# Start-up of the patch embedding: first image unit and token weights loaded, split into high and low parts, and multiplied in three pieces

A Trainium2 kernel in raw Bass, reviewed for correctness before it was run.

## The reference

~~~python
import numpy as np
import jax
import jax.numpy as jnp
def _softmax(x, axis=-1):
    return jax.nn.softmax(x, axis=axis)
def _gelu(x):
    return jax.nn.gelu(x, approximate=True)
def _silu(x):
    return jax.nn.silu(x)
def _sigmoid(x):
    return jax.nn.sigmoid(x)
def _layernorm(x, axis=-1, eps=1e-05):
    m = jnp.mean(x, axis=axis, keepdims=True)
    v = jnp.var(x, axis=axis, keepdims=True)
    return (x - m) / jnp.sqrt(v + eps)
def _scatter_add(tgt, idx, src, axis=0):
    return tgt.at[idx].add(src)
def _segment_sum(src, seg, n):
    return jax.ops.segment_sum(src, seg, n)
kernel_name = 'mk_early_fusion_d1_tok_img1024_r4_94a5b7'
def setup_inputs(seed: int=0):
    np.random.seed(seed)
    _w = jnp.asarray
    def _rec_inputs():
        import jax
        import jax.numpy as jnp
        _rk = jax.random.key(seed)
        x = -0.00016672 + 0.999947 * jax.random.normal(jax.random.fold_in(_rk, 1), (64, 3, 96, 96), jnp.float32)
        txt = 0.00180885 + 1.15405 * jax.random.normal(jax.random.fold_in(_rk, 2), (64, 77, 256), jnp.float32)
        return (x, txt)
    x, txt = _rec_inputs()
    def _L0_tok_setup():
        import jax, jax.numpy as jnp
        import numpy as np
        PATCH = 16
        def _patchify(x, p):
            B, C, H, W = x.shape
            nh, nw = (H // p, W // p)
            x = x.reshape(B, C, nh, p, nw, p)
            x = x.transpose(0, 2, 4, 1, 3, 5)
            return x.reshape(B, nh * nw, C * p * p)
        key = jax.random.key(seed)
        k1, k2, k3, k4, k5 = jax.random.split(key, 5)
        B, C, H = (64, 3, 96)
        d_model = 256
        p = PATCH
        num_patches = (H // p) ** 2
        in_dim = p * p * C
        x = jax.random.normal(k1, (B, C, H, H), dtype=jnp.float32)
        bound = 1.0 / np.sqrt(in_dim)
        W = jax.random.uniform(k2, (d_model, in_dim), dtype=jnp.float32, minval=-bound, maxval=bound)
        b = jax.random.uniform(k3, (d_model,), dtype=jnp.float32, minval=-bound, maxval=bound)
        cls_token = jax.random.normal(k4, (1, 1, d_model), dtype=jnp.float32)
        pos_enc = jax.random.normal(k5, (1, num_patches + 1, d_model), dtype=jnp.float32)
        return {'x': x, 'W': W, 'b': b, 'cls_token': cls_token, 'pos_enc': pos_enc}
    _L0_tok_all = _L0_tok_setup()
    _L0_tok_in = {k: v for k, v in _L0_tok_all.items() if k in ('W', 'b', 'cls_token', 'pos_enc')}
    del _L0_tok_all
    def _L0_attn_setup():
        import jax, jax.numpy as jnp
        import numpy as np
        B, S, E, H = (4, 1024, 256, 16)
        D = E // H
        def _xavier(key, out_f, in_f):
            lim = float(np.sqrt(6.0 / (in_f + out_f)))
            return jax.random.uniform(key, (out_f, in_f), jnp.float32, -lim, lim)
        def _feature_map(t):
            return jax.nn.elu(t) + 1.0
        key = jax.random.key(seed)
        ks = jax.random.split(key, 9)
        x = jax.random.normal(ks[0], (B, S, E), jnp.float32)
        Wq = _xavier(ks[1], E, E)
        Wk = _xavier(ks[2], E, E)
        Wv = _xavier(ks[3], E, E)
        Wo = _xavier(ks[4], E, E)
        bq = jnp.zeros((E,), jnp.float32)
        bk = jnp.zeros((E,), jnp.float32)
        bv = jnp.zeros((E,), jnp.float32)
        bo = jnp.zeros((E,), jnp.float32)
        return {'x': x, 'Wq': Wq, 'bq': bq, 'Wk': Wk, 'bk': bk, 'Wv': Wv, 'bv': bv, 'Wo': Wo, 'bo': bo}
    _L0_attn_all = _L0_attn_setup()
    _L0_attn_in = {k: v for k, v in _L0_attn_all.items() if k in ('Wq', 'bq', 'Wk', 'bk', 'Wv', 'bv', 'Wo', 'bo')}
    del _L0_attn_all
    def _L0_ffn_setup():
        import jax, jax.numpy as jnp
        import numpy as np
        B, S, H, I, E = (2, 1024, 256, 128, 8)
        key = jax.random.key(seed)
        ks = jax.random.split(key, 5)
        scale_h = 1.0 / np.sqrt(H)
        scale_i = 1.0 / np.sqrt(I)
        return {'hidden_states': jax.random.normal(ks[0], (B, S, H), dtype=jnp.float32), 'gate_w': jax.random.normal(ks[1], (E, H), dtype=jnp.float32) * scale_h, 'w_gate': jax.random.normal(ks[2], (E, I, H), dtype=jnp.float32) * scale_h, 'w_up': jax.random.normal(ks[3], (E, I, H), dtype=jnp.float32) * scale_h, 'w_down': jax.random.normal(ks[4], (E, H, I), dtype=jnp.float32) * scale_i}
    _L0_ffn_all = _L0_ffn_setup()
    _L0_ffn_in = {k: v for k, v in _L0_ffn_all.items() if k in ('gate_w', 'w_gate', 'w_up', 'w_down')}
    del _L0_ffn_all
    return {'x': x, 'txt': txt, 'L0_tok_W': _L0_tok_in['W'], 'L0_tok_b': _L0_tok_in['b'], 'L0_tok_cls_token': _L0_tok_in['cls_token'], 'L0_tok_pos_enc': _L0_tok_in['pos_enc'], 'L0_attn_Wq': _L0_attn_in['Wq'], 'L0_attn_bq': _L0_attn_in['bq'], 'L0_attn_Wk': _L0_attn_in['Wk'], 'L0_attn_bk': _L0_attn_in['bk'], 'L0_attn_Wv': _L0_attn_in['Wv'], 'L0_attn_bv': _L0_attn_in['bv'], 'L0_attn_Wo': _L0_attn_in['Wo'], 'L0_attn_bo': _L0_attn_in['bo'], 'L0_ffn_gate_w': _L0_ffn_in['gate_w'], 'L0_ffn_w_gate': _L0_ffn_in['w_gate'], 'L0_ffn_w_up': _L0_ffn_in['w_up'], 'L0_ffn_w_down': _L0_ffn_in['w_down']}
def reference(x, txt, L0_tok_W, L0_tok_b, L0_tok_cls_token, L0_tok_pos_enc, L0_attn_Wq, L0_attn_bq, L0_attn_Wk, L0_attn_bk, L0_attn_Wv, L0_attn_bv, L0_attn_Wo, L0_attn_bo, L0_ffn_gate_w, L0_ffn_w_gate, L0_ffn_w_up, L0_ffn_w_down):
    import jax
    import jax.numpy as jnp
    def _L0_tok_ref(x, W, b, cls_token, pos_enc):
        import jax, jax.numpy as jnp
        import numpy as np
        PATCH = 16
        def _patchify(x, p):
            B, C, H, W = x.shape
            nh, nw = (H // p, W // p)
            x = x.reshape(B, C, nh, p, nw, p)
            x = x.transpose(0, 2, 4, 1, 3, 5)
            return x.reshape(B, nh * nw, C * p * p)
        B = x.shape[0]
        patches = _patchify(x, PATCH)
        proj = jnp.einsum('bnf,df->bnd', patches, W) + b
        cls = jnp.broadcast_to(cls_token, (B, 1, cls_token.shape[-1]))
        out = jnp.concatenate([cls, proj], axis=1) + pos_enc
        return out
    def _L0_attn_ref(x, Wq, bq, Wk, bk, Wv, bv, Wo, bo):
        import jax, jax.numpy as jnp
        import numpy as np
        B, S, E, H = (4, 1024, 256, 16)
        D = E // H
        def _xavier(key, out_f, in_f):
            lim = float(np.sqrt(6.0 / (in_f + out_f)))
            return jax.random.uniform(key, (out_f, in_f), jnp.float32, -lim, lim)
        def _feature_map(t):
            return jax.nn.elu(t) + 1.0
        b, s, _ = x.shape
        Q = (x @ Wq.T + bq).reshape(b, s, H, D)
        K = (x @ Wk.T + bk).reshape(b, s, H, D)
        V = (x @ Wv.T + bv).reshape(b, s, H, D)
        Q = _feature_map(Q)
        K = _feature_map(K)
        KV = jnp.einsum('bshd,bshe->bhde', K, V)
        K_sum = K.sum(axis=1)
        Z = 1.0 / (jnp.einsum('bshd,bhd->bsh', Q, K_sum) + 1e-06)
        out = jnp.einsum('bshd,bhde,bsh->bshe', Q, KV, Z)
        out = out.reshape(b, s, E)
        out = out @ Wo.T + bo
        return out
    def _L0_ffn_ref(hidden_states, gate_w, w_gate, w_up, w_down):
        import jax, jax.numpy as jnp
        import numpy as np
        B, S, H, I, E = (2, 1024, 256, 128, 8)
        b, s, h = hidden_states.shape
        x = hidden_states.reshape(-1, h)
        logits = x @ gate_w.T
        top_v = jnp.max(logits, axis=-1)
        sel = jnp.argmax(logits, axis=-1)
        rw = jax.nn.sigmoid(top_v)
        out = jnp.zeros_like(x)
        n_exp = gate_w.shape[0]
        for e in range(n_exp):
            mask = (sel == e).astype(x.dtype)
            xs = x * (rw * mask)[:, None]
            g = xs @ w_gate[e].T
            u = xs @ w_up[e].T
            out = out + u * jax.nn.silu(g) @ w_down[e].T
        return out.reshape(b, s, h)
    h = _L0_tok_ref(x, L0_tok_W, L0_tok_b, L0_tok_cls_token, L0_tok_pos_enc)
    h = jnp.concatenate([h, txt], axis=1)
    h = h + _L0_attn_ref(_layernorm(h, axis=-1), L0_attn_Wq, L0_attn_bq, L0_attn_Wk, L0_attn_bk, L0_attn_Wv, L0_attn_bv, L0_attn_Wo, L0_attn_bo)
    h = h + _L0_ffn_ref(_layernorm(h, axis=-1), L0_ffn_gate_w, L0_ffn_w_gate, L0_ffn_w_up, L0_ffn_w_down)
    return h
_drawn_inputs = setup_inputs
def setup_inputs(seed=0):
    import zlib
    import numpy as np
    out = dict(_drawn_inputs(seed))
    spreads = {'L0_attn_bq': (0.0, 2.0),
     'L0_attn_bk': (0.0, 2.0),
     'L0_attn_bv': (0.0, 0.1),
     'L0_attn_bo': (0.0, 0.1)}
    factors = {}
    for name, (base, spread) in spreads.items():
        noise = np.random.default_rng([zlib.crc32(name.encode()), seed]).standard_normal(out[name].shape)
        drawn = base * np.exp(spread * noise) if base else spread * noise
        out[name] = jnp.asarray(drawn.astype(out[name].dtype))
    for name, factor in factors.items():
        out[name] = (out[name] * factor).astype(out[name].dtype)
    return out
~~~

## The kernel before

This version passed the check below.

Parts that the change does not touch are left out, as marked.

~~~python
from contextlib import ExitStack
import numpy as np
import concourse.bass as bass
from concourse import mybir
F32 = mybir.dt.float32
F32R = mybir.dt.float32r
BF16 = mybir.dt.bfloat16
I32 = mybir.dt.int32
U32 = mybir.dt.uint32
ALU = mybir.AluOpType
ACT = mybir.ActivationFunctionType
AX_X = mybir.AxisListType.X
P = 128
IMAGES = 64
PAIRS = IMAGES // 2
PATCHES = 36
CLS_AT = PATCHES
TXT = 77
TOK = PATCHES + 1 + TXT
TOKENS = IMAGES * TOK
D = 256
KC = D // P
FEAT = 768
FC = FEAT // P
HEADS = 16
DH = D // HEADS
HPC = P // DH
KVW = P + HPC
EXPERTS = 8
INNER = 128
REGION = TOKENS + P
ROW = D + 4
MEAN, GAIN, ID = D, D + 1, D + 2
QW = 256
PT = IMAGES * PATCHES // P
POS_TILES = 9
SEL_W = P + PATCHES + 1
POS_N, POS_LOW = PATCHES + 3, 64
POS_K = POS_LOW + 48
TILES = (TOKENS + EXPERTS * (P - 1)) // P
NO_TOKEN = 1 << 20
EARLY_PAIRS = 23
EARLY_TILES = 32
LATE_TILES = TILES - EARLY_TILES
ENDS_W = 2 * EXPERTS + 1
assert EARLY_TILES <= (EARLY_PAIRS * 2 * TOK - EXPERTS * (P - 1)) // P and EARLY_TILES == LATE_TILES
LN_EPS = 1e-5
Z_EPS = 1e-6
CONSTS = {
# ... lines 50 to 53 left out
CONST_W = sum(w for _, w in CONSTS.values())
SLOT_W = EARLY_TILES * EXPERTS + EARLY_TILES
ROW_SETS = [range(0, 1), range(1, 2), range(2, 3), range(3, 4), range(4, 6), *(range(n, min(n + 3, 32)) for n in range(6, 32, 3))]
KGW = D + EXPERTS
RANK_AT, EARLY_AT = KC * KVW, 320
SOLO = 24
BIAS_O, BIAS_K, BIAS_V, BIAS_W = 0, KGW, 2 * KGW, 2 * KGW + D
BIAS_ROWS, BIAS_ONE, BIAS_R = (0, 64, 96), 32, 112
X_RING = 3
class Turn:
# ... lines 64 to 72 left out
    def within(self, count):
        return not self.fixed or 0 <= self.n < count
    def upto(self, back=0, per=1):
        return per * (self.n - back + 1)
    def slot(self, ring):
        return self.c % ring
    def rounds(self, ring, back=0):
        return self.m * (self.unroll // ring) + (self.c - back) // ring + 1
def build(nc, x, txt, w_tok, pos, wq, bq, wkgv, wo, wo_rows, bias, bv, bo_col, wgu, wdown, ids, consts, slots, out):
    scratch = nc.dram_tensor("sorted_rows", (EXPERTS * REGION + P, ROW), F32, kind="Internal").ap()
    with ExitStack() as ctx:
        def sb(name, shape, dt=F32, at=ctx):
            return at.enter_context(nc.sbuf_tensor(name, shape, dt))
        def parts(name, shape, at=ctx):
            return sb(name + "_hi", shape, F32R, at), sb(name + "_lo", shape, F32R, at)
        def ps(name, shape):
            return ctx.enter_context(nc.psum_tensor(name, shape, F32))
        def sem(name):
            return ctx.enter_context(nc.semaphore(name))
# ... lines 92 to 142 left out
        with ExitStack() as room:
            xp_hi, xp_lo = parts("xp", [P, X_RING, FC, P], room)
            posb = sb("posb", [P, POS_TILES, D], at=room)
            pos_s = sb("pos_s", [POS_K, SEL_W + D], at=room)
            pos_r = sb("pos_r", [POS_K, SEL_W + D], F32R, room)
            w_tok_hi, w_tok_lo = parts("w_tok", [P, FC, D], room)
            bias_s = sb("bias_s", [BIAS_R, BIAS_W], at=room)
            bo_s = sb("bo_s", [P, KC, BIAS_R], at=room)
# ... lines 151 to 188 left out
        X_UNIT = FC * P
        sizes = [4 * X_UNIT, FC * D, KC * (KGW + D), KC * D, KC * KGW, KC * D]
        starts = [sum(sizes[:n]) for n in range(len(sizes) + 1)]
        assert starts[-1] <= staging.shape[1]
        x_in, w_tok_raw, wkgv_raw, wq_raw, wo_raw, wo_rows_s = (staging[:, a:b] for a, b in zip(starts, starts[1:]))
        gate_c = wkgv_raw.rearrange("p (k w) -> p k w", k=KC)[:, :, D:KGW]
        wo_gate = wo_raw.rearrange("p (k w) -> p k w", k=KC)[:, :, D:]
        GU, DOWN = KC * 2 * INNER, D
# ... lines 197 to 203 left out
        def turn_a_bank(t):
            return (b_w if t.n < SOLO or t.n % 2 == 0 else b_att)[:, 0, 0:P]
        def down_bank(t):
            return (b_w if t.n < SOLO or t.n % 2 == 0 else b_att)[:, 1, 0:D]
        def had_bank(t):
            return t.n if t.n <= SOLO else t.n - 1
        gate_mean, wo_gates, bo_gate = b_v[:, 0:EXPERTS], b_v[:, EXPERTS:3 * EXPERTS], b_v[0:BIAS_R, 3 * EXPERTS:4 * EXPERTS]
        def turn_attn_bank(p):
            return b_t if p < PAIRS - 1 else b_att[:, 0, :]
        def out_banks(p):
            return b_w if p < PAIRS - 1 else b_att
        def v_by_pe(p):
            return 9 <= p <= 20 or p >= 26
        def rank_bank(p):
            return b_att[0:TOK, int(p == PAIRS - 3), RANK_AT:RANK_AT + 2 * EXPERTS]
        early_held, early_ends = b_att[0:EXPERTS, 0, EARLY_AT:EARLY_AT + 1], b_att[0:1, 0, EARLY_AT:EARLY_AT + ENDS_W]
        early_before = b_att[0:EXPERTS, 0, EARLY_AT + 32:EARLY_AT + 33]
        region_ends, region_end = b_att[0:1, 1, RANK_AT:RANK_AT + EXPERTS], b_att[0:EXPERTS, 1, EARLY_AT:EARLY_AT + 1]
        tile_ends = b_att[0:1, 1, EARLY_AT + 32:EARLY_AT + 32 + ENDS_W]
        def b_tile(banks, t, width, start=0):
            return banks[t.slot(2)][:, start:start + width]
        s_const = sem("s_const")
        s_tokw = sem("s_tokw")
        s_tokw2 = sem("s_tokw2")
        s_small = sem("s_small")
        s_weights = sem("s_weights")
        s_expert_w = [sem(f"s_expert_w{e}") for e in range(EXPERTS)]
        s_prep = sem("s_prep")
        s_cls_rows = sem("s_cls_rows")
        s_pos = sem("s_pos")
        pos_split = sem("pos_split")
        pos_done = sem("pos_done")
        posb_ready = sem("posb_ready")
        weight_hi = sem("weight_hi")
        s_posb = sem("s_posb")
        w_hi = sem("w_hi")
        w_lo = sem("w_lo")
        weight_step = sem("weight_step")
        x_loaded = [sem(f"x_loaded{k}") for k in range(4)]
        x_hi_ready = sem("x_hi_ready")
        x_lo_ready = sem("x_lo_ready")
        unit_done = sem("unit_done")
        patches_ready = sem("patches_ready")
# ... lines 247 to 313 left out
        actT_hi_ready = sem("actT_hi_ready")
        actT_lo_ready = sem("actT_lo_ready")
        down_done = sem("down_done")
        result_ready = sem("result_ready")
        early_pe = sem("early_pe")
        early_chain = sem("early_chain")
        early_ready = sem("early_ready")
        stored = [sem(f"stored{k}") for k in range(4)]
        SMALL_DMAS, WEIGHT_DMAS = 2, 5
        CONST_DMAS = 3
        EXPERT_LOAD = 16
        DRAIN_B, STEPS_B = 5, range(5, TILES + 3)
        GU_STEPS, DOWN_STEPS = (8, 9, 11, 12, 14, 15, 17, 18), (10, 13, 16, 19)
        def ahead(eng, value):
            return value if isinstance(value, int) else eng.to_reg(value)
        def straight(steps, step):
            for i in steps:
                step(Turn(0, i))
        def zero_tails(eng, experts):
            eng.wait_ge(table_ready, 1)
            tail = [eng.alloc_register(f"tail{e}") for e in experts]
            eng.reg_load(tail, tail_at[0:1, experts[0]:experts[-1] + 1])
            for register in tail:
                at = eng.snap(register, min_val=0, max_val=EXPERTS * REGION - P)
                eng.dma_start(scratch[bass.ds(at, P), :], tail_rows[:]).then_inc(tail_zeroed, 16)
        def units(eng, unit, order):
            for what in order:
                if what == "steady":
                    with eng.Fori(1, PT // 4) as m:
                        for c in range(4):
                            unit(Turn(m, c))
                elif isinstance(what, int):
                    unit(Turn(0, what))
                else:
                    what()
        def row_pieces(pairs):
# ... lines 350 to 362 left out
        def _(sp):
            def load_unit(u):
                k = u.slot(4)
                if u.had(4):
                    sp.wait_ge(x_lo_ready, u.upto(4))
                sp.dma_start(x_in[:, k * X_UNIT:(k + 1) * X_UNIT], x[bass.ds(u.n, 1)]).then_inc(x_loaded[k], 16)
            def load_text(n):
                p = Turn(0, n)
                if p.had(2):
                    sp.wait_ge(mv1_ready, p.upto(2))
                sp.dma_start(rows_all[CLS_AT + 1:TOK, 2 * n:2 * n + 2, 0:D],
                             txt[:, 2 * n:2 * n + 2]).then_inc(s_in[p.slot(2)], 16)
            def patch_rows(k):
                for image, t, first, end in row_pieces(ROW_SETS[k]):
                    at = first - image * PATCHES
                    sp.wait_ge(patches_ready, t + 1)
                    sp.dma_start(rows_all[at:at + end - first, image, 0:D],
                                 patch_out[first - t * P:end - t * P, t]).then_inc(patch_in[k], 16)
            def load_expert(e):
                at, end = e * (GU + DOWN), (e + 1) * (GU + DOWN)
                sp.wait_ge(h2_ready, (end - 1) // (2 * ROW) + 1)
                sp.dma_start(expert_raw[:, at:at + GU], wgu[:, e * GU:(e + 1) * GU]).then_inc(s_expert_w[e], 16)
                sp.dma_start(expert_raw[:, at + GU:end], wdown[:, e * DOWN:(e + 1) * DOWN]).then_inc(s_expert_w[e], 16)
            def cls_rows(n):
                half = slice(n * IMAGES // 2, (n + 1) * IMAGES // 2)
                sp.dma_start(rows_all[CLS_AT:CLS_AT + 1, half, 0:D],
                             cls_row[:].rearrange("p (a d) -> p a d", a=1).to_broadcast([1, IMAGES // 2, D])
                             ).then_inc(s_cls_rows, 16)
            W_HALF = FC // 2 * D
            sp.dma_start(pos_s[:], pos).then_inc(s_pos, 16)
            sp.dma_start(w_tok_raw[:, 0:W_HALF], w_tok[:, 0:W_HALF]).then_inc(s_tokw, 16)
            load_unit(Turn(0, 0))
            sp.dma_start(w_tok_raw[:, W_HALF:], w_tok[:, W_HALF:]).then_inc(s_tokw2, 16)
            load_unit(Turn(0, 1))
            for n in (2, 3):
                load_unit(Turn(0, n))
            sp.dma_start(con_s[:], consts).then_inc(s_const, 16)
            sp.dma_start(ids_s[:], ids).then_inc(s_const, 16)
            sp.dma_start(slots_s[:], slots).then_inc(s_const, 16)
            sp.dma_start(bq_s[:], bq).then_inc(s_small, 16)
            sp.dma_start(bv_s[:], bv).then_inc(s_small, 16)
            load_unit(Turn(0, 4))
            sp.dma_start(wkgv_raw, wkgv).then_inc(s_weights, 16)
            load_unit(Turn(0, 5))
            sp.dma_start(wo_rows_s, wo_rows).then_inc(s_weights, 16)
            sp.dma_start(bo_s[:], bo_col).then_inc(s_weights, 16)
            load_unit(Turn(0, 6))
            sp.dma_start(wo_raw, wo).then_inc(s_weights, 16)
            load_unit(Turn(0, 7))
            sp.dma_start(wq_raw, wq).then_inc(s_weights, 16)
            sp.wait_ge(posb_ready, 6)
            cls_rows(0)
            load_unit(Turn(0, 8))
            load_unit(Turn(0, 9))
            load_unit(Turn(0, 10))
            patch_rows(0)
            load_text(0)
            load_unit(Turn(0, 11))
            patch_rows(1)
            load_text(1)
            load_unit(Turn(0, 12))
            load_unit(Turn(0, 13))
            patch_rows(2)
            load_unit(Turn(0, 14))
            load_unit(Turn(0, 15))
            patch_rows(3)
            load_unit(Turn(0, 16))
            load_unit(Turn(0, 17))
            load_text(2)
            load_text(3)
            patch_rows(4)
            load_text(4)
            patch_rows(5)
            load_text(5)
            sp.wait_ge(w_lo, 2)
            sp.wait_ge(x_lo_ready, PT)
            sp.wait_ge(weight_step, 3)
            sp.wait_ge(gate_pe, 2)
            cls_rows(1)
            for n in range(6, PAIRS):
                if n < len(ROW_SETS):
                    patch_rows(n)
                if n in GU_STEPS:
                    load_expert(GU_STEPS.index(n))
                load_text(n)
            start = [sp.alloc_register(f"start{k}") for k in range(4)]
            def load_tile(t):
                k = t.slot(4)
                if t.had(4):
                    sp.wait_ge(row_loaded[k], 16 * t.rounds(4, 4))
                if k == 0:
                    sp.reg_load(start, slot_row[0:1, t.n:t.n + 4])
# ... lines 455 to 477 left out
        def _(pool):
            G = nc.gpsimd
# ... lines 480 to 555 left out
            def bias_parts(columns):
                for r, first in enumerate(BIAS_ROWS):
                    below = slice(first, BIAS_R)
                    whole, part = bias_s[below, columns], bias_bf[below, columns]
                    bias_link(G.tensor_copy(part, whole))
                    if r < 2:
                        rest = slice(BIAS_ROWS[r + 1], BIAS_R)
                        bias_link(G.tensor_tensor(bias_s[rest, columns], bias_s[rest, columns], bias_bf[rest, columns], ALU.subtract))
            bias_link(G.memset(bias_s[:], 0.0))
            bias_link(G.memset(bias_bf[BIAS_ROWS[1]:], 0.0))
            bias_link(G.memset(bias_s[BIAS_ONE:BIAS_ONE + 1, BIAS_K:BIAS_K + D], 1.0))
            pool.wait_ge(s_bias, 16 * len(BIAS_ROWS))
            bias_parts(slice(BIAS_K, BIAS_W))
            bias_parts(slice(0, D))
            pool.wait_ge(bo_gate_ready, 1)
            bias_parts(slice(D, BIAS_K))
            step(-2)
            step(-1)
            pool.wait_ge(s_const, 16 * CONST_DMAS)
            pool.wait_ge(s_posb, 2)
            pool.wait_ge(patches_ready, PT)
            for i in range(PAIRS + 1):
                step(i)
            count_chosen(PAIRS - 2)
            scatter(PAIRS - 3)
# ... lines 581 to 587 left out
            def tile_step(j):
                if (j - 2).within(TILES):
                    t = j - 2
                    k = t.slot(4)
                    pool.wait_ge(result_ready, t.upto())
                    G.indirect_dma_start(
                        out=out, out_offset=bass.IndirectOffsetOnAxis(ap=rows_all[:, t.n, ID:ID + 1].bitcast(I32), axis=0),
                        in_=result[:, k, :], in_offset=None,
                        bounds_check=TOKENS - 1, oob_is_err=False).then_inc(stored[k], 16)
            straight(range(0, DRAIN_B), tile_step)
            straight(STEPS_B, tile_step)
        @block.scalar
        def _(act):
            S = nc.scalar
            def unit(u):
                k = u.slot(4)
                act.wait_ge(x_loaded[k], 16 * u.rounds(4))
                if u.had(X_RING):
                    act.wait_ge(unit_done, u.upto(X_RING))
                S.copy(xp_hi[:, u.slot(X_RING)].rearrange("p f n -> p (f n)"), x_in[:, k * X_UNIT:(k + 1) * X_UNIT]).then_inc(x_hi_ready, 1)
            def turned(bank=b_t):
                return bank[:, 0:4 * TOK].rearrange("p (k t) -> p k t", k=KC)
            def gate_up_high(e):
                act.wait_ge(s_expert_w[e], 32)
                at = e * (GU + DOWN)
                S.copy(wgu_hi[:, e].rearrange("p k d -> p (k d)"), expert_raw[:, at:at + GU]).then_inc(gu_hi_ready, 1)
            def down_high(n):
                for e in (2 * n, 2 * n + 1):
                    act.wait_ge(s_expert_w[e], 32)
                    at = e * (GU + DOWN) + GU
                    last = S.copy(wdown_hi[:, e], expert_raw[:, at:at + DOWN])
                last.then_inc(down_hi_ready, 2)
            def attention_high(p):
                act.wait_ge(turn_attn_done, p + 1)
                if p >= 1:
                    act.wait_ge(wo_done, p)
                S.copy(attnT_hi[:], turned(turn_attn_bank(p))).then_inc(attnT_hi_ready, 1)
            def tanh(p):
                act.wait_ge(top_n_ready, p + 1)
# ... lines 627 to 643 left out
            def keys(p):
                act.wait_ge(kg_done, p + 1)
                if p >= 4:
                    act.wait_ge(logits_ready, p - 3)
                S.copy(gate_part[:, p % 4], b_kg[0:TOK, :, D:KGW]).then_inc(gate_part_ready, 1)
                if p >= 1:
                    act.wait_ge(k_ready, p)
                S.activation(k_exp[:], b_kg[0:TOK, :, 0:D], ACT.Exp, bias=one_neg[0:TOK, :]).then_inc(kv_parts, 1)
            def values(p):
                act.wait_ge(kvp_done, p + 1)
                act.wait_ge(kvm_done, p)
                S.copy(v_sb[:, :, :, 0:P].rearrange("p b k e -> p (b k) e"),
                       b_v[0:TOK, :].rearrange("p (a e) -> p a e", e=P)).then_inc(v_ready, 1)
            def denominators(p):
# ... lines 658 to 663 left out
            def tokens_high(p):
                act.wait_ge(turn_done, p + 1)
                if p >= 2:
                    act.wait_ge(q_done, p - 1)
                S.copy(xnT_hi[:, p % 2, :, 0:2 * TOK], turned()).then_inc(xnT_hi_ready, 1)
            def queries(p):
                act.wait_ge(q_done, p + 1)
# ... lines 671 to 688 left out
                if 0 <= i:
                    keys(i)
                    if v_by_pe(i):
                        values(i)
                if 0 <= i - 3:
                    centred(i - 3)
                if 0 <= i - 1:
                    denominators(i - 1)
                if 0 <= i + 1 < PAIRS:
                    tokens_high(i + 1)
                if 0 <= i:
                    queries(i)
            def w_tok_part(h, arrived):
                half, at = slice(h * FC // 2, (h + 1) * FC // 2), slice(h * FC // 2 * D, (h + 1) * FC // 2 * D)
                act.wait_ge(arrived, 16)
                S.copy(w_tok_hi[:, half].rearrange("p f d -> p (f d)"), w_tok_raw[:, at]).then_inc(w_hi, 1)
            def positions(n):
                act.wait_ge(pos_done, n + 2)
                S.copy(posb[:, 2 * n:2 * n + 2].rearrange("p t d -> p (t d)"), pos_bank(n)).then_inc(posb_ready, 1)
            def positions_last():
                act.wait_ge(pos_done, 1)
                S.copy(posb[:, POS_TILES - 1], pos_bank(4)[:, 0:D]).then_inc(posb_ready, 1)
                S.copy(cls_row[:], pos_bank(4)[0:1, D:2 * D]).then_inc(posb_ready, 1)
            def weight_high(n):
                act.wait_ge(s_weights, 16 * WEIGHT_DMAS)
                act.wait_ge(gate_step, (1, 2, 2)[n])
                raw, hi = ((wkgv_raw, wkgv_hi), (wq_raw, wq_hi), (wo_raw, wo_hi))[n]
                S.copy(hi[:].rearrange("p k d -> p (k d)"), raw).then_inc(weight_hi, 1)
            act.wait_ge(bias_step, 1)
            for row in BIAS_ROWS:
                act.dma_start(bias_s[row:row + 1, :], bias).then_inc(s_bias, 16)
            w_tok_part(0, s_tokw)
            unit(Turn(0, 0))
            w_tok_part(1, s_tokw2)
            unit(Turn(0, 1))
            positions_last()
            positions(0)
            unit(Turn(0, 2))
            positions(1)
            positions(2)
            unit(Turn(0, 3))
            positions(3)
            for n in range(4, PT):
                unit(Turn(0, n))
                if 12 <= n < 15:
                    weight_high(n - 12)
# ... lines 735 to 738 left out
            def tile_step(j):
                if j.within(TILES):
                    t = j
                    act.wait_ge(gu_done, t.upto())
                    S.activation(silu_g[:, t.slot(2)], b_tile(b_gu, t, INNER), ACT.Silu,
                                 scale=rows_all[:, t.n, GAIN:GAIN + 1]).then_inc(silu_ready, 1)
                if (j + 2).within(TILES):
                    t = j + 2
                    act.wait_ge(turn_x_done, t.upto())
                    S.copy(xsT_hi[:, t.slot(4)], b_tile(b_x, t, KC * P).rearrange("p (k t) -> p k t", k=KC)).then_inc(xsT_hi_ready, 1)
                if (j - 1).within(TILES):
                    t = j - 1
                    act.wait_ge(turn_a_done, t.upto())
                    if t.had(2):
                        act.wait_ge(down_done, t.upto(2))
                    S.copy(actT_hi[:, t.slot(2)], turn_a_bank(t)).then_inc(actT_hi_ready, 1)
            attention_high(PAIRS - 2)
            S.activation(silu_ahead[:], bq_s[:, 0:1], ACT.Silu)
# ... lines 757 to 769 left out
        @block.vector
        def _(dve):
            V = nc.vector
            def low(to, whole, high):
                return V.tensor_tensor(to, whole, high.bitcast(F32), ALU.subtract)
            V.memset(tail_rows[:, 0:ID], 0.0)
            V.memset(tail_rows[:, ID:].bitcast(I32), NO_TOKEN)
            V.memset(half_neg[:], -0.5)
            V.memset(one_neg[:], -1.0)
            V.memset(z_eps[:], Z_EPS)
            V.memset(average[:], 1.0 / D)
            V.memset(ones_bf[:], 1.0).then_inc(s_prep, 1)
            def w_tok_part(h):
                half, at = slice(h * FC // 2, (h + 1) * FC // 2), slice(h * FC // 2 * D, (h + 1) * FC // 2 * D)
                dve.wait_ge(w_hi, h + 1)
                low(w_tok_lo[:, half].rearrange("p f d -> p (f d)"), w_tok_raw[:, at],
                    w_tok_hi[:, half].rearrange("p f d -> p (f d)")).then_inc(w_lo, 1)
            def position():
                for k in range(2):
                    V.memset(xnT_hi[:, k, :, 2 * TOK:].bitcast(F32), 0.0)
                    last = V.memset(xnT_lo[:, k, :, 2 * TOK:].bitcast(F32), 0.0)
                last.then_inc(s_posb, 1)
                dve.wait_ge(s_pos, 16)
                V.tensor_copy(pos_r[:], pos_s[:]).then_inc(pos_split, 1)
                dve.wait_ge(pos_split, 1)
                low(pos_r[POS_LOW:, SEL_W:], pos_s[POS_LOW:, SEL_W:], pos_r[POS_LOW:, SEL_W:]).then_inc(pos_split, 1)
            def tables():
                dve.wait_ge(s_const, 16 * CONST_DMAS)
                V.tensor_copy(earlier[:], con["c_earlier"])
# ... lines 799 to 801 left out
            def patches_out(t):
                dve.wait_ge(unit_done, t.upto())
                if t.n < POS_TILES:
                    dve.wait_ge(posb_ready, t.n // 2 + 3 if t.n < POS_TILES - 1 else 1)
                V.tensor_tensor(patch_out[:, t.n], patch_bank(t), posb[:, t.n % POS_TILES], ALU.add).then_inc(patches_ready, 1)
            def unit(u):
                k = u.slot(4)
                dve.wait_ge(x_hi_ready, u.upto())
                low(xp_lo[:, u.slot(X_RING)].rearrange("p f n -> p (f n)"), x_in[:, k * X_UNIT:(k + 1) * X_UNIT],
                    xp_hi[:, u.slot(X_RING)].rearrange("p f n -> p (f n)")).then_inc(x_lo_ready, 1)
                if u.had(2):
                    patches_out(u - 2)
# ... lines 814 to 823 left out
            def stats_1(p):
# ... lines 825 to 832 left out
                if p >= 2:
                    dve.wait_ge(rstd1_step, 5 * (p - 1))
                stats(lambda b: rows_all[0:TOK, 2 * p + b, 0:D], stats1, mv1[:, p % 2], stats1_done, mv1_ready, p)
            def tokens_low(p):
                dve.wait_ge(xnT_hi_ready, p + 1)
                low(xnT_lo[:, p % 2, :, 0:2 * TOK], turned(), xnT_hi[:, p % 2, :, 0:2 * TOK]).then_inc(xnT_lo_ready, 1)
            def attention_low(p):
                dve.wait_ge(attnT_hi_ready, p + 1)
                low(attnT_lo[:], turned(turn_attn_bank(p)), attnT_hi[:]).then_inc(attnT_lo_ready, 1)
            def masked(p):
                dve.wait_ge(kvm_done, p + 1)
# ... lines 844 to 938 left out
            def down_low(n):
                dve.wait_ge(down_hi_ready, 2 * n + 2)
                for e in (2 * n, 2 * n + 1):
                    at = e * (GU + DOWN) + GU
                    last = low(wdown_lo[:, e], expert_raw[:, at:at + DOWN], wdown_hi[:, e])
                last.then_inc(down_lo_ready, 2)
            def early_link(ins, count):
# ... lines 946 to 1019 left out
                V.tensor_copy(bias_s[:, BIAS_O + D:BIAS_K], bo_gate).then_inc(bo_gate_ready, 1)
            def weight_low(n):
                whole, high, to = ((wkgv_raw, wkgv_hi, wkgv_lo), (wq_raw, wq_hi, wq_lo), (wo_raw, wo_hi, wo_lo))[n]
                dve.wait_ge(weight_hi, n + 1)
                low(to[:].rearrange("p k d -> p (k d)"), whole, high[:].rearrange("p k d -> p (k d)")).then_inc(weight_step, 1)
            def room_setup():
                for n in (PT - 2, PT - 1):
                    patches_out(Turn(0, n))
                dve.wait_ge(patches_ready, PT)
                V.memset(v_sb[:, :, :, P:], 1.0)
                V.memset(rows[:, :, :, ID + 1:], 0.0).then_inc(room_ready, 1)
            units(dve, unit, [
                position, lambda: w_tok_part(0), 0, lambda: w_tok_part(1), 1, 2, 3, 4, 5, tables, *range(6, 10),
                gate_centred, 10, 11, gate_columns, 12, lambda: weight_low(0), 13, lambda: weight_low(1), lambda: step(-2), 14,
                lambda: weight_low(2), 15, 16, 17, lambda: step(-1), room_setup])
            for i in range(PAIRS):
                step(i)
            def tile_step(j):
                if j.within(TILES):
                    t = j
                    dve.wait_ge(silu_ready, t.upto())
                    V.scalar_tensor_tensor(act_u[:, t.slot(2)], b_tile(b_gu, t, INNER, INNER), rows_all[:, t.n, GAIN:GAIN + 1],
                                           silu_g[:, t.slot(2)], ALU.mult, ALU.mult).then_inc(act_ready, 1)
                if (j + 2).within(TILES):
                    t = j + 2
                    dve.wait_ge(xsT_hi_ready, t.upto())
                    low(xsT_lo[:, t.slot(4)], b_tile(b_x, t, KC * P).rearrange("p (k t) -> p k t", k=KC),
                        xsT_hi[:, t.slot(4)]).then_inc(xsT_lo_ready, 1)
                if (j - 1).within(TILES):
                    t = j - 1
                    dve.wait_ge(actT_hi_ready, t.upto())
                    low(actT_lo[:, t.slot(2)], turn_a_bank(t), actT_hi[:, t.slot(2)]).then_inc(actT_lo_ready, 1)
                if (j - 2).within(TILES):
                    t = j - 2
                    dve.wait_ge(down_done, t.upto())
                    if t.had(4):
                        dve.wait_ge(stored[t.slot(4)], 16 * t.rounds(4, 4))
                    V.scalar_tensor_tensor(result[:, t.slot(4)], rows_all[:, t.n, 0:D], rows_all[:, t.n, MEAN:MEAN + 1],
                                           down_bank(t), ALU.add, ALU.add).then_inc(result_ready, 1)
            def table_link(ins, count):
# ... lines 1060 to 1110 left out
        @block.tensor
        def _(pe):
            T = nc.tensor
            def product(to, left, right, start, stop):
                (left_hi, left_lo), (right_hi, right_lo) = left, right
                T.matmul(to, left_hi, right_hi, start=start, stop=False)
                T.matmul(to, left_hi, right_lo, start=False, stop=False)
                return T.matmul(to, left_lo, right_hi, start=False, stop=stop)
            def unit(u):
                xk = u.slot(X_RING)
                if u.had(4):
                    pe.wait_ge(patches_ready, u.upto(4))
                pe.wait_ge(x_lo_ready, u.upto())
                for f in range(FC):
                    if u.fixed and u.n == 0 and f % (FC // 2) == 0:
                        pe.wait_ge(w_lo, f // (FC // 2) + 1)
                    last = product(patch_bank(u), (xp_hi[:, xk, f, :], xp_lo[:, xk, f, :]),
                                   (w_tok_hi[:, f, :], w_tok_lo[:, f, :]), f == 0, f == FC - 1)
                last.then_inc(unit_done, 1)
            def rank(p):
                pe.wait_ge(chosen_ready, p + 1)
                if p >= 1:
                    pe.wait_ge(so_far_ready, p)
                if p < PAIRS - 3:
                    pe.wait_ge(attn_ready, p + 3)
                elif p == PAIRS - 3:
                    pe.wait_ge(attn_ready, PAIRS)
                else:
                    pe.wait_ge(place_ready, p)
                if p == PAIRS - 2:
# ... lines 1141 to 1150 left out
            def key_value(p):
                pe.wait_ge(k_ready, p + 1)
                pe.wait_ge(v_ready, p + 1)
                if p == 0:
                    pe.wait_ge(room_ready, 1)
                else:
                    pe.wait_ge(attn_ready, p)
                for b in range(2):
# ... lines 1159 to 1172 left out
            def project(p):
                k_, tokens = p % 2, [slice(b * TOK, (b + 1) * TOK) for b in range(2)]
                pe.wait_ge(xnT_lo_ready, p + 1)
                if p >= 1:
# ... lines 1177 to 1187 left out
                for b in range(2):
# ... lines 1189 to 1191 left out
                    for k in range(KC):
                        last = product(to, (xnT_hi[:, k_, k, tokens[b]], xnT_lo[:, k_, k, tokens[b]]),
                                       (wkgv_hi[:, k, KGW:], wkgv_lo[:, k, KGW:]), k == 0 and not v_by_pe(p), k == KC - 1)
                last.then_inc(kvp_done, 1)
            def project_out(p):
# ... lines 1197 to 1200 left out
                for b in range(2):
                    to = out_banks(p)[0:TOK, b, 0:KGW]
                    T.matmul(to, ones_bf[:], bias_bf[:, BIAS_O:BIAS_K], start=True, stop=False)
                    for c in range(KC):
                        at = slice(b * TOK, (b + 1) * TOK)
                        last = product(to, (attnT_hi[:, c, at], attnT_lo[:, c, at]), (wo_hi[:, c, :], wo_lo[:, c, :]),
                                       False, c == KC - 1)
# ... lines 1208 to 1289 left out
            def early_step(n):
                pe.wait_ge(s_const, 16 * CONST_DMAS)
                pe.wait_ge(s_posb, 1)
                step(n)
            def position(t, bank, at):
                start = t * P % PATCHES
                return T.matmul(bank[:, at:at + D], pos_r[:, start:start + P], pos_r[:, SEL_W:], start=True, stop=True)
            def positions():
# ... lines 1298 to 1301 left out
                for n in range(4):
                    position(2 * n, pos_bank(n), 0)
                    position(2 * n + 1, pos_bank(n), D).then_inc(pos_done, 1)
            positions()
            units(pe, unit, [0, 1, 2, lambda: pe.wait_ge(posb_ready, 2), *range(3, 9), gate_centre, 9, 10, gate_weights,
                             *range(11, 17), lambda: early_step(-1), 17])
            pe.wait_ge(s_posb, 2)
# ... lines 1309 to 1322 left out
            def tile_step(j):
# ... lines 1324 to 1326 left out
                if j.within(TILES):
                    t = j
                    e = expert(t)
                    if t.n == 0:
# ... lines 1331 to 1333 left out
                        pe.wait_ge(down_lo_ready, EXPERTS)
                    pe.wait_ge(xsT_lo_ready, t.upto())
                    for k in range(KC):
                        last = product(b_tile(b_gu, t, 2 * INNER), (xsT_hi[:, t.slot(4), k, :], xsT_lo[:, t.slot(4), k, :]),
                                       (wgu_hi[:, bass.ds(e, 1), k, :], wgu_lo[:, bass.ds(e, 1), k, :]), k == 0, k == KC - 1)
                    last.then_inc(gu_done, 1)
                if (j + 2).within(TILES):
# ... lines 1341 to 1343 left out
                    if t.n == 1:
                        pe.wait_ge(attnT_lo_ready, PAIRS - 1)
                    pe.wait_ge(row_loaded[t.slot(4)], 16 * t.rounds(4))
                    for k in range(KC):
                        last = T.transpose(b_tile(b_x, t, P, k * P), rows_all[:, t.n, k * P:(k + 1) * P], ident)
                    last.then_inc(turn_x_done, 1)
                if (j - 1).within(TILES):
                    t = j - 1
                    pe.wait_ge(act_ready, t.upto())
                    if t.n == 0:
                        pe.wait_ge(logits_ready, PAIRS - 1)
                    else:
                        pe.wait_ge(actT_lo_ready, had_bank(t))
                    T.transpose(turn_a_bank(t), act_u[:, t.slot(2)], ident).then_inc(turn_a_done, 1)
                if (j - 2).within(TILES):
                    t = j - 2
                    e = expert(t)
                    pe.wait_ge(actT_lo_ready, t.upto())
                    if t.had(1):
                        pe.wait_ge(result_ready, had_bank(t))
# ... lines 1364 to 1395 left out
def constants():
# ... lines 1397 to 1402 left out
    tables = {
# ... lines 1404 to 1406 left out
        "c_weight8": np.tile((EXPERTS - e).astype(f), (TOK, 1)),
# ... lines 1408 to 1447 left out
def kernel(**inputs):
# ... lines 1449 to 1457 left out
    layout = {
# ... lines 1459 to 1469 left out
        "bv": _np.tile(v["attn_bv"][None], (P, 1)),
# ... lines 1471 to 1480 left out
    for name, a in layout.items():
        a = _np.ascontiguousarray(a)
        arrays[f"in_{name}"] = a
        args[name] = nc.dram_tensor(f"in_{name}", a.shape, _mybir.dt.from_np(a.dtype), kind="ExternalInput").ap()
    out = nc.dram_tensor("out_0", (TOKENS, D), _mybir.dt.float32, kind="ExternalOutput").ap()
# ... lines 1486 to 1489 left out
~~~

## The change

The change shortens the time before the first matmul of unit 0. The token weight and the first unit of `x` are brought in as three interleaved column pieces. ScalarE, VectorE and TensorE follow piece by piece, so the first products start after a third of the data has arrived. GpSimd's bias splitting is held until four units have been split, so that it stays out of VectorE's way in this phase.

~~~diff
--- before.py
+++ after.py
@@ -223,9 +223,11 @@
         def b_tile(banks, t, width, start=0):
             return banks[t.slot(2)][:, start:start + width]
         s_const = sem("s_const")
         s_tokw = sem("s_tokw")
-        s_tokw2 = sem("s_tokw2")
+        s_first = sem("s_first")
+        first_hi = sem("first_hi")
+        first_lo = sem("first_lo")
         s_small = sem("s_small")
         s_weights = sem("s_weights")
         s_expert_w = [sem(f"s_expert_w{e}") for e in range(EXPERTS)]
         s_prep = sem("s_prep")
@@ -322,8 +324,15 @@
         SMALL_DMAS, WEIGHT_DMAS = 2, 5
         CONST_DMAS = 3
         EXPERT_LOAD = 16
         DRAIN_B, STEPS_B = 5, range(5, TILES + 3)
+        FIRST = 3
+        def w_piece(n):
+            return slice(n * FC // FIRST * D, (n + 1) * FC // FIRST * D)
+        def x_piece(n):
+            return slice(n * FC // FIRST * P, (n + 1) * FC // FIRST * P)
+        def x_arrived(u):
+            return 16 * (u.rounds(4) - int(u.slot(4) == 0))
         GU_STEPS, DOWN_STEPS = (8, 9, 11, 12, 14, 15, 17, 18), (10, 13, 16, 19)
         def ahead(eng, value):
             return value if isinstance(value, int) else eng.to_reg(value)
         def straight(steps, step):
@@ -387,13 +396,14 @@
                 half = slice(n * IMAGES // 2, (n + 1) * IMAGES // 2)
                 sp.dma_start(rows_all[CLS_AT:CLS_AT + 1, half, 0:D],
                              cls_row[:].rearrange("p (a d) -> p a d", a=1).to_broadcast([1, IMAGES // 2, D])
                              ).then_inc(s_cls_rows, 16)
-            W_HALF = FC // 2 * D
             sp.dma_start(pos_s[:], pos).then_inc(s_pos, 16)
-            sp.dma_start(w_tok_raw[:, 0:W_HALF], w_tok[:, 0:W_HALF]).then_inc(s_tokw, 16)
-            load_unit(Turn(0, 0))
-            sp.dma_start(w_tok_raw[:, W_HALF:], w_tok[:, W_HALF:]).then_inc(s_tokw2, 16)
+            for n in range(FIRST):
+                at = w_piece(n)
+                sp.dma_start(w_tok_raw[:, at], w_tok[:, at]).then_inc(s_tokw, 16)
+                at = x_piece(n)
+                sp.dma_start(x_in[:, at], x[0:1][:, :, at]).then_inc(s_first, 16)
             load_unit(Turn(0, 1))
             for n in (2, 3):
                 load_unit(Turn(0, n))
             sp.dma_start(con_s[:], consts).then_inc(s_const, 16)
@@ -433,9 +443,9 @@
             patch_rows(4)
             load_text(4)
             patch_rows(5)
             load_text(5)
-            sp.wait_ge(w_lo, 2)
+            sp.wait_ge(w_lo, FIRST)
             sp.wait_ge(x_lo_ready, PT)
             sp.wait_ge(weight_step, 3)
             sp.wait_ge(gate_pe, 2)
             cls_rows(1)
@@ -564,8 +574,9 @@
             bias_link(G.memset(bias_s[:], 0.0))
             bias_link(G.memset(bias_bf[BIAS_ROWS[1]:], 0.0))
             bias_link(G.memset(bias_s[BIAS_ONE:BIAS_ONE + 1, BIAS_K:BIAS_K + D], 1.0))
             pool.wait_ge(s_bias, 16 * len(BIAS_ROWS))
+            pool.wait_ge(x_lo_ready, 4)
             bias_parts(slice(BIAS_K, BIAS_W))
             bias_parts(slice(0, D))
             pool.wait_ge(bo_gate_ready, 1)
             bias_parts(slice(D, BIAS_K))
@@ -600,9 +611,9 @@
         def _(act):
             S = nc.scalar
             def unit(u):
                 k = u.slot(4)
-                act.wait_ge(x_loaded[k], 16 * u.rounds(4))
+                act.wait_ge(x_loaded[k], x_arrived(u))
                 if u.had(X_RING):
                     act.wait_ge(unit_done, u.upto(X_RING))
                 S.copy(xp_hi[:, u.slot(X_RING)].rearrange("p f n -> p (f n)"), x_in[:, k * X_UNIT:(k + 1) * X_UNIT]).then_inc(x_hi_ready, 1)
             def turned(bank=b_t):
@@ -697,12 +708,15 @@
                 if 0 <= i + 1 < PAIRS:
                     tokens_high(i + 1)
                 if 0 <= i:
                     queries(i)
-            def w_tok_part(h, arrived):
-                half, at = slice(h * FC // 2, (h + 1) * FC // 2), slice(h * FC // 2 * D, (h + 1) * FC // 2 * D)
-                act.wait_ge(arrived, 16)
-                S.copy(w_tok_hi[:, half].rearrange("p f d -> p (f d)"), w_tok_raw[:, at]).then_inc(w_hi, 1)
+            def first_unit():
+                for n in range(FIRST):
+                    act.wait_ge(s_tokw, 16 * (n + 1))
+                    S.copy(w_tok_hi[:].rearrange("p f d -> p (f d)")[:, w_piece(n)], w_tok_raw[:, w_piece(n)]).then_inc(w_hi, 1)
+                    act.wait_ge(s_first, 16 * (n + 1))
+                    S.copy(xp_hi[:, 0].rearrange("p f n -> p (f n)")[:, x_piece(n)], x_in[:, x_piece(n)]).then_inc(
+                        x_hi_ready if n == FIRST - 1 else first_hi, 1)
             def positions(n):
                 act.wait_ge(pos_done, n + 2)
                 S.copy(posb[:, 2 * n:2 * n + 2].rearrange("p t d -> p (t d)"), pos_bank(n)).then_inc(posb_ready, 1)
             def positions_last():
@@ -716,11 +730,9 @@
                 S.copy(hi[:].rearrange("p k d -> p (k d)"), raw).then_inc(weight_hi, 1)
             act.wait_ge(bias_step, 1)
             for row in BIAS_ROWS:
                 act.dma_start(bias_s[row:row + 1, :], bias).then_inc(s_bias, 16)
-            w_tok_part(0, s_tokw)
-            unit(Turn(0, 0))
-            w_tok_part(1, s_tokw2)
+            first_unit()
             unit(Turn(0, 1))
             positions_last()
             positions(0)
             unit(Turn(0, 2))
@@ -778,13 +790,19 @@
             V.memset(one_neg[:], -1.0)
             V.memset(z_eps[:], Z_EPS)
             V.memset(average[:], 1.0 / D)
             V.memset(ones_bf[:], 1.0).then_inc(s_prep, 1)
-            def w_tok_part(h):
-                half, at = slice(h * FC // 2, (h + 1) * FC // 2), slice(h * FC // 2 * D, (h + 1) * FC // 2 * D)
-                dve.wait_ge(w_hi, h + 1)
-                low(w_tok_lo[:, half].rearrange("p f d -> p (f d)"), w_tok_raw[:, at],
-                    w_tok_hi[:, half].rearrange("p f d -> p (f d)")).then_inc(w_lo, 1)
+            def first_unit():
+                for n in range(FIRST):
+                    dve.wait_ge(w_hi, n + 1)
+                    low(w_tok_lo[:].rearrange("p f d -> p (f d)")[:, w_piece(n)], w_tok_raw[:, w_piece(n)],
+                        w_tok_hi[:].rearrange("p f d -> p (f d)")[:, w_piece(n)]).then_inc(w_lo, 1)
+                    if n < FIRST - 1:
+                        dve.wait_ge(first_hi, n + 1)
+                    else:
+                        dve.wait_ge(x_hi_ready, 1)
+                    low(xp_lo[:, 0].rearrange("p f n -> p (f n)")[:, x_piece(n)], x_in[:, x_piece(n)],
+                        xp_hi[:, 0].rearrange("p f n -> p (f n)")[:, x_piece(n)]).then_inc(x_lo_ready if n == FIRST - 1 else first_lo, 1)
             def position():
                 for k in range(2):
                     V.memset(xnT_hi[:, k, :, 2 * TOK:].bitcast(F32), 0.0)
                     last = V.memset(xnT_lo[:, k, :, 2 * TOK:].bitcast(F32), 0.0)
@@ -1028,9 +1046,9 @@
                 dve.wait_ge(patches_ready, PT)
                 V.memset(v_sb[:, :, :, P:], 1.0)
                 V.memset(rows[:, :, :, ID + 1:], 0.0).then_inc(room_ready, 1)
             units(dve, unit, [
-                position, lambda: w_tok_part(0), 0, lambda: w_tok_part(1), 1, 2, 3, 4, 5, tables, *range(6, 10),
+                position, first_unit, 1, 2, 3, 4, 5, tables, *range(6, 10),
                 gate_centred, 10, 11, gate_columns, 12, lambda: weight_low(0), 13, lambda: weight_low(1), lambda: step(-2), 14,
                 lambda: weight_low(2), 15, 16, 17, lambda: step(-1), room_setup])
             for i in range(PAIRS):
                 step(i)
@@ -1119,12 +1137,18 @@
             def unit(u):
                 xk = u.slot(X_RING)
                 if u.had(4):
                     pe.wait_ge(patches_ready, u.upto(4))
-                pe.wait_ge(x_lo_ready, u.upto())
+                if u.n > 0:
+                    pe.wait_ge(x_lo_ready, u.upto())
                 for f in range(FC):
-                    if u.fixed and u.n == 0 and f % (FC // 2) == 0:
-                        pe.wait_ge(w_lo, f // (FC // 2) + 1)
+                    n = f * FIRST // FC
+                    if u.n == 0 and f * FIRST % FC == 0:
+                        pe.wait_ge(w_lo, n + 1)
+                        if n < FIRST - 1:
+                            pe.wait_ge(first_lo, n + 1)
+                        else:
+                            pe.wait_ge(x_lo_ready, 1)
                     last = product(patch_bank(u), (xp_hi[:, xk, f, :], xp_lo[:, xk, f, :]),
                                    (w_tok_hi[:, f, :], w_tok_lo[:, f, :]), f == 0, f == FC - 1)
                 last.then_inc(unit_done, 1)
             def rank(p):
~~~

## The check

The check is the build for the chip, then a run in the instruction-level simulator with its race detector on. The run must end, and the outputs must be finite and agree with the reference within bounds. The ways it can end:

A. it passes
B. a data race: two accesses to the same memory (SBUF, PSUM or DRAM) that nothing orders, a PSUM bank conflict among them
C. a semaphore race: a wait that different increments can meet, or an increment or clear that is not ordered with a wait and can change what the wait sees
D. deadlock or hang: instructions wait on each other for ever, whether the build finds the cycle, the simulator stops, or the run times out
E. NaN or inf turns up in an output or on the way
F. wrong values: finite, but they differ from the reference by more than the check allows
G. a read of memory that was never written or still holds another tile's data, or an access out of bounds
H. the build refuses the kernel: no space, an operand or instruction that the hardware rules do not allow, or a check of the builder such as low-precision accumulation
I. the chip stops the program with an error

## The review, before the run

**Load semaphores of the first unit (most risk).** SP runs `for n in range(FIRST)` and issues six DMAs with no wait between them. Three increment `s_tokw` by 16 and three increment `s_first` by 16. ScalarE then waits on prefixes: `act.wait_ge(s_tokw, 16 * (n + 1))` and `act.wait_ge(s_first, 16 * (n + 1))`, that is 16, 32 and 48.

Only the wait for 48 needs every increment. When ScalarE waits for 16 on `s_tokw`, all three weight DMAs may be in flight. The Trainium skill's page "DMA: Bandwidth & Descriptors" says that a DMA's 16 comes from up to 16 engines finishing independently. It also says that completion is not FIFO per issuing engine, and that two in-flight DMAs sharing a semaphore can meet the earlier wait early.

For example, 10 increments from piece 0 and 6 from piece 1 make 16 while part of piece 0 is missing. `S.copy(w_tok_hi...[:, w_piece(0)], w_tok_raw[:, w_piece(0)])` would then read bytes still being written. `s_first` has the same shape at 16 and 32.

The rest of the kernel avoids this pattern:
- The old code used `s_tokw` and `s_tokw2`, one DMA each.
- `gate_up_high` needs only the first of two expert DMAs, yet waits for 32.
- `s_weights`, `s_const` and `s_bias` are waited for in total.
- `x_loaded[k]` has one load in flight, because `load_unit` waits for `x_lo_ready`.

**ScalarE to VectorE.** `w_hi` gets 3 increments, waited for as 1, 2, 3. `first_hi` gets 2, waited for as 1, 2. The third x piece increments `x_hi_ready` once, waited for as 1. All increments of each come from one in-order engine, so the prefix waits are sound. Later units still see `x_hi_ready` equal to n + 1.

**VectorE to TensorE.** `w_lo` gets 3, `first_lo` 2 and `x_lo_ready` 1 for unit 0. With FC = 6, `f * FIRST % FC == 0` holds at f = 0, 2, 4, giving n = 0, 1, 2. TensorE waits for `w_lo` 1, 2, 3, `first_lo` 1, 2 and then `x_lo_ready` 1. Pieces cover f = 0–1, 2–3 and 4–5, so every operand is covered. For u.n > 0 the old wait stays.

**Round count of slot 0.** Unit 0 no longer increments `x_loaded[0]`. `x_arrived` gives 16 for unit 4, 32 for unit 8, 48 for unit 12 and 64 for unit 16. Slots 1 to 3 are unchanged.

**Reuse.** `load_unit(4)` waits for `x_lo_ready` 1, which VectorE posts after its last read of slot 0 and after ScalarE's last copy. `xp_hi` slot 0 is rewritten by unit 3 after `unit_done` 1. SP's later wait moved from 2 to `FIRST` on `w_lo`, matching the new count.

**Deadlock.** The new `pool.wait_ge(x_lo_ready, 4)` needs units 0 to 3 only. The first bias memset, which ScalarE needs through `bias_step`, comes before it. The visible gate work comes after unit 8 on TensorE and unit 9 on VectorE. No cycle is visible.

**Shapes and bounds.** Weight pieces are 512 columns and end at 1536 = FC·D. x pieces are 256 columns and end at 768 = FC·P. `x[0:1][:, :, at]` needs a three-dimensional `x`, which the flat `x_in` destination of `load_unit` suggests.

**Numerics and PSUM.** The same high and low split and the same product order with one start and one stop. No bank changes hands.

The place that deserves the least trust is the pair of prefix waits on `s_tokw` and `s_first`. The rest closes. A detector that took same-queue DMAs as completing in order would let it pass; the style of the surrounding code suggests otherwise.

A 15%, B 8%, C 70%, D 2%, E 1%, F 1%, G 1%, H 2%, I 0%.

Forecast: C.

## The result

The version failed with a semaphore race.

~~~text
SemaphoreRace: Activation (I-2716) waits for semaphore $101 s_tokw >= 16, which can be met by SP (I-53) (incremented it to 16) and also by SP (I-57) (incremented it to 48): on hardware the wait may pass after either.
~~~

## The repair

A later version passed the same check. Against the failing version:

~~~diff
--- before.py
+++ after.py
@@ -217,20 +217,20 @@
         def rank_bank(p):
             return b_att[0:TOK, int(p == PAIRS - 3), RANK_AT:RANK_AT + 2 * EXPERTS]
         early_held, early_ends = b_att[0:EXPERTS, 0, EARLY_AT:EARLY_AT + 1], b_att[0:1, 0, EARLY_AT:EARLY_AT + ENDS_W]
         early_before = b_att[0:EXPERTS, 0, EARLY_AT + 32:EARLY_AT + 33]
         region_ends, region_end = b_att[0:1, 1, RANK_AT:RANK_AT + EXPERTS], b_att[0:EXPERTS, 1, EARLY_AT:EARLY_AT + 1]
         tile_ends = b_att[0:1, 1, EARLY_AT + 32:EARLY_AT + 32 + ENDS_W]
         def b_tile(banks, t, width, start=0):
             return banks[t.slot(2)][:, start:start + width]
         s_const = sem("s_const")
-        s_tokw = sem("s_tokw")
-        s_first = sem("s_first")
+        s_tokw = [sem(f"s_tokw{n}") for n in range(3)]
+        s_first = [sem(f"s_first{n}") for n in range(3)]
         first_hi = sem("first_hi")
         first_lo = sem("first_lo")
         s_small = sem("s_small")
         s_weights = sem("s_weights")
         s_expert_w = [sem(f"s_expert_w{e}") for e in range(EXPERTS)]
         s_prep = sem("s_prep")
         s_cls_rows = sem("s_cls_rows")
         s_pos = sem("s_pos")
         pos_split = sem("pos_split")
@@ -394,21 +394,21 @@
                 sp.dma_start(expert_raw[:, at + GU:end], wdown[:, e * DOWN:(e + 1) * DOWN]).then_inc(s_expert_w[e], 16)
             def cls_rows(n):
                 half = slice(n * IMAGES // 2, (n + 1) * IMAGES // 2)
                 sp.dma_start(rows_all[CLS_AT:CLS_AT + 1, half, 0:D],
                              cls_row[:].rearrange("p (a d) -> p a d", a=1).to_broadcast([1, IMAGES // 2, D])
                              ).then_inc(s_cls_rows, 16)
             sp.dma_start(pos_s[:], pos).then_inc(s_pos, 16)
             for n in range(FIRST):
                 at = w_piece(n)
-                sp.dma_start(w_tok_raw[:, at], w_tok[:, at]).then_inc(s_tokw, 16)
+                sp.dma_start(w_tok_raw[:, at], w_tok[:, at]).then_inc(s_tokw[n], 16)
                 at = x_piece(n)
-                sp.dma_start(x_in[:, at], x[0:1][:, :, at]).then_inc(s_first, 16)
+                sp.dma_start(x_in[:, at], x[0:1][:, :, at]).then_inc(s_first[n], 16)
             load_unit(Turn(0, 1))
             for n in (2, 3):
                 load_unit(Turn(0, n))
             sp.dma_start(con_s[:], consts).then_inc(s_const, 16)
             sp.dma_start(ids_s[:], ids).then_inc(s_const, 16)
             sp.dma_start(slots_s[:], slots).then_inc(s_const, 16)
             sp.dma_start(bq_s[:], bq).then_inc(s_small, 16)
             sp.dma_start(bv_s[:], bv).then_inc(s_small, 16)
             load_unit(Turn(0, 4))
@@ -705,21 +705,21 @@
                     centred(i - 3)
                 if 0 <= i - 1:
                     denominators(i - 1)
                 if 0 <= i + 1 < PAIRS:
                     tokens_high(i + 1)
                 if 0 <= i:
                     queries(i)
             def first_unit():
                 for n in range(FIRST):
-                    act.wait_ge(s_tokw, 16 * (n + 1))
+                    act.wait_ge(s_tokw[n], 16)
                     S.copy(w_tok_hi[:].rearrange("p f d -> p (f d)")[:, w_piece(n)], w_tok_raw[:, w_piece(n)]).then_inc(w_hi, 1)
-                    act.wait_ge(s_first, 16 * (n + 1))
+                    act.wait_ge(s_first[n], 16)
                     S.copy(xp_hi[:, 0].rearrange("p f n -> p (f n)")[:, x_piece(n)], x_in[:, x_piece(n)]).then_inc(
                         x_hi_ready if n == FIRST - 1 else first_hi, 1)
             def positions(n):
                 act.wait_ge(pos_done, n + 2)
                 S.copy(posb[:, 2 * n:2 * n + 2].rearrange("p t d -> p (t d)"), pos_bank(n)).then_inc(posb_ready, 1)
             def positions_last():
                 act.wait_ge(pos_done, 1)
                 S.copy(posb[:, POS_TILES - 1], pos_bank(4)[:, 0:D]).then_inc(posb_ready, 1)
                 S.copy(cls_row[:], pos_bank(4)[0:1, D:2 * D]).then_inc(posb_ready, 1)
~~~

## Why

**The lines.** In `first_unit` ScalarE waits with `act.wait_ge(s_tokw, 16 * (n + 1))`, so for 16, 32 and 48. SP raises that one semaphore from three DMAs, `sp.dma_start(w_tok_raw[:, at], w_tok[:, at]).then_inc(s_tokw, 16)`. It issues them from a plain loop with no wait between them, so all three can be in flight together.

**The message.** The loop issues weight, x, weight, x, weight, x. If instruction numbers follow that order, I-53 is weight piece 0, I-55 piece 1 and I-57 piece 2. The values fit: I-53 took `s_tokw` to 16, and I-57 took it to 48 as the third increment. In the simulated run the pieces may well have landed in order.

The checker asks whether anything forces that order, and nothing does. If some engines post their increments for pieces 1 and 2 before others have finished piece 0, `s_tokw` can reach 16 with part of piece 0 missing, and `wait_ge(s_tokw, 16)` passes. ScalarE then copies `w_tok_raw[:, w_piece(0)]`, columns 0 to 511, before all of them have arrived. The wait for 16 names a count, while the copy needs one particular DMA.

The wait for 32 is open in the same way, since increments from all three pieces can make 32 while part of piece 1 is missing. The wait for 48 needs all three and is sound.

`s_first` repeats the pattern for x: three unordered DMAs against `act.wait_ge(s_first, 16 * (n + 1))`. The tool printed only the first `s_tokw` wait. No run shown tells whether it would have reported `s_first` next, but the code has the same structure.

**What changed against the passing version.** Before the change each half of the weights had its own semaphore, `s_tokw` and `s_tokw2`, with one DMA each. Unit 0 used `x_loaded[0]`, with one load in flight. Cutting the loads into three pieces while sharing a semaphore introduced the fault.

**The repair.** `s_tokw` and `s_first` become lists of three semaphores. Each DMA increments its own, `.then_inc(s_tokw[n], 16)` and `.then_inc(s_first[n], 16)`. ScalarE waits with `act.wait_ge(s_tokw[n], 16)` and `act.wait_ge(s_first[n], 16)`. Each semaphore now has one DMA, and 16 is its whole increment, so passing the wait means that piece has landed.

This cures the fault rather than silencing the check. The pieces, the issue order and the overlap are as before, and no wait for all three pieces had to be added. Every changed line of the repair belongs to the cure.

**What the repair leaves alone.** `w_hi`, `first_hi`, `w_lo` and `first_lo` are still shared over the pieces and waited for by prefix. Each is raised by one in-order compute engine, and the later version passed with them. `x_arrived`, the GpSimd wait on `x_lo_ready` and the slice `x[0:1][:, :, at]` also stand unchanged in the passing version.

**Not settled.** The message names I-57 and not I-55 as the second candidate, and nothing shown says why. No run of a version that repairs only `s_tokw` is shown.

## On a chip

Yes, it could do harm: by the Trainium skill's page "DMA: Bandwidth & Descriptors", DMAs complete in no fixed order per issuing engine, and two in flight on one semaphore can meet the earlier wait together. ScalarE could then form `w_tok_hi` or `xp_hi` from bytes that have not landed, and the patch projection could come out wrong with no error. That consequence is read from the code; no chip run is shown.

## The review in hindsight

The review forecast C and named the cause. The deciding step was to ask which of the waits need every increment: "Only the wait for 48 needs every increment." From there it used the skill's rule that completion is not FIFO per issuing engine, and compared the shared semaphore with the old pair `s_tokw` and `s_tokw2`.

It also separated these waits from the prefix waits on `w_hi` and `first_hi`, where one in-order engine makes every increment. The repair leaves those untouched and passes.

One statement reached too far. "The rest of the kernel avoids this pattern" was supported by the semaphores it listed, but the waits on `patch_in` and `s_cls_rows`, which also take several DMAs each, lie in lines left out. The forecast did not depend on it.

## What to carry to other kernels

When one load is cut into several DMAs, list for each semaphore the unordered DMAs that can be in flight together on it, and check that every wait that needs one of them needs all of them. Unless it needs the increments of all of them, a wait for 16·(n+1) on a semaphore shared by unordered DMAs does not say that piece n has landed, even when one engine issues them in order. Give each piece its own semaphore when the pieces are consumed one at a time. For a prefix count on compute instructions, check that a single in-order engine makes all the increments, or that waits order each increment after the ones before it, and that each is attached to the instruction that produces the data, or to the last of them on that engine.
